# A change to a kernel

A Trainium2 kernel in raw Bass. Each change is traced through the code before it is run; then its result is given, and at the end why.

## The inputs

From the reference program:

~~~python
kernel_name = 'mk_seq_postln_d1_jaxref_r8_7d66d2'
~~~

The reference program's inputs, by name, type and shape:

~~~text
L0_attn_x: float32 [4, 1024, 256]
L0_attn_in_proj_w: float32 [1160, 256]
L0_attn_conv_w: float32 [640, 4]
L0_attn_conv_b: float32 [640]
L0_attn_dt_bias: float32 [8]
L0_attn_A_log: float32 [8]
L0_attn_D: float32 [8]
L0_attn_ssm_norm_w: float32 [512]
L0_attn_out_proj_w: float32 [256, 512]
L0_attn_norm_mamba_w: float32 [256]
L0_attn_norm_moe_w: float32 [256]
L0_attn_gate_w: float32 [8, 256]
L0_attn_w1: float32 [8, 1024, 256]
L0_attn_w2: float32 [8, 256, 1024]
L0_attn_sp1_w: float32 [128, 256]
L0_attn_sp1_b: float32 [128]
L0_attn_sp2_w: float32 [128, 128]
L0_attn_sp2_b: float32 [128]
L0_attn_harm_w: float32 [5, 128]
L0_attn_harm_b: float32 [5]
L0_attn_unc_w: float32 [1, 128]
L0_attn_unc_b: float32 [1]
L0_attn_tox_w: float32 [1, 128]
L0_attn_tox_b: float32 [1]
L0_ffn_w_gate: int8 [256, 1024]
L0_ffn_w_up: int8 [256, 1024]
L0_ffn_w_down: int8 [1024, 256]
L0_ffn_s_gate: float32 [1024]
L0_ffn_s_up: float32 [1024]
L0_ffn_s_down: float32 [256]
~~~

## The kernel

This version passes the check below. Parts that the changes do not touch are left out, as marked.

~~~python
from contextlib import ExitStack
import concourse.bass as bass
from concourse import mybir
F32 = mybir.dt.float32
F32R = mybir.dt.float32r
I32 = mybir.dt.int32
U32 = mybir.dt.uint32
I8 = mybir.dt.int8
ALU = mybir.AluOpType
ACT = mybir.ActivationFunctionType
AX = mybir.AxisListType
P = 128
D = 256
KD = D // P
B, L = 4, 1024
T = B * L
DI = 512
KI = DI // P
NS = 64
NH = 8
HD = DI // NH
CONV = DI + 2 * NS
KC = CONV // P
TAPS = 4
PROJ = 2 * DI + 2 * NS + NH
COL_X, COL_BC, COL_DT = DI, 2 * DI, 2 * DI + 2 * NS
GT = 512
CH = GT // P
NG = T // GT
NE = 8
FF = 1024
KF = FF // P
ROWS = 256
# ... lines 34 to 44 left out
def bcast(ap, dim, n):
    ap = ap.unsqueeze(dim)
    shape = list(ap.shape)
    shape[dim] = n
    return ap.to_broadcast(shape)
def flat(ap):
    return ap.rearrange("p a b -> p (a b)")
def wait(eng, sem, value):
    if value > 0:
        eng.wait_ge(sem, value)
FFN_W = 2 * KD * FF + KF * D
MAX_ITEMS = 2 * T // ROWS + NE
NQ = CH * NG
SEQ = L // P
# ... lines 59 to 71 left out
    def __call__(self, instruction, passed=None):
# ... lines 73 to 77 left out
def inters(q):
    return q - (q + SEQ - 1) // SEQ
def keeps(q):
    return q - q // SEQ
# ... lines 82 to 85 left out
def mamba_phase(nc, io, dram, cst, routing):
    with ExitStack() as ctx:
        def sb(name, shape, dt=F32):
            return ctx.enter_context(nc.sbuf_tensor(name, shape, dt))
        def sem(name):
            return ctx.enter_context(nc.semaphore(name))
        ident, le, gt, lt, ones = cst["ident"], cst["le"], cst["gt"], cst["lt"], cst["ones"]
        half, zero1 = cst["half"], cst["zero1"]
        w_hi = sb("w_hi", [P, KD, PROJ], F32R)
        w_lo = sb("w_lo", [P, KD, PROJ], F32R)
# ... lines 96 to 100 left out
        conv_w = sb("conv_w", [P, KC, TAPS])
# ... lines 102 to 104 left out
        dt_bias = sb("dt_bias", [P, CH, NH])
        a_log = sb("a_log", [P, CH, NH])
        a_neg = sb("a_neg", [P, CH, NH])
        side = sb("side", [P, 3 * NS])
# ... lines 109 to 111 left out
        h_hi = sb("h_hi", [P, KD, GT], F32R)
        h_lo = sb("h_lo", [P, KD, GT], F32R)
        soft = sb("soft", [P, 7, CH * NH])
        dt = sb("dt", [P, 2, CH * NH])
        dt_end = sb("dt_end", [P, 2, CH * NH])
        la = sb("la", [P, CH, NH])
        pex = sb("pex", [P, 2, 2 * CH * NH + CH * NH // 2])
        la_t = sb("la_t", [P, LA_T, NH, P])
        decay = sb("decay", [P, DECAYS, NH, P])
        raw = sb("raw", [P, 2, KC, TAPS - 1 + GT])
        conv = sb("conv", [P, CONVS, GT])
# ... lines 123 to 136 stand in the diff
        h1_sq = sb("h1_sq", [P, D])
        tail_stat = sb("tail_stat", [P, 2, 8])
        h1 = sb("h1", [P, 2, D])
# ... lines 140 to 153 left out
        iota_e = sb("iota_e", [P, NE])
        base_e = sb("base_e", [P, NE])
        items_i = sb("items_i", [P, NE], I32)
# ... lines 157 to 163 stand in the diff
        xmt_ps = bank[2][:, 0:KD * P]
        state_ps, out_ps, logit_ps = bank[7][:, 0:DI // 2], bank[7][:, 0:D], bank[7][:, 0:NE]
        s = {n: sem(n) for n in (
            "weights_in", "small_in", "w_split", "w_scaled", "a_exp", "a_ready", "iota_ready", "sides_ready",
            "x_loaded0", "x_loaded1", "x_loaded2", "ss_ready", "ms_ready", "rs_ready", "xn_ready", "ht_done",
            "h_hi_ready", "h_lo_ready", "dt_done", "soft_in", "soft_exp", "soft_link", "la_ready", "cum_done",
            "pex_ready", "dtend_ready", "lat_ready", "seg_done", "decay_ready", "tile_done", "raw_ready",
            "tap_ready", "conv_link", "conv_ready", "xbc_ready", "c_moved0", "c_moved1", "halo_ready",
            "z_done", "z_ready", "s1_done", "b_ready", "cb_ready", "xdt_ready", "m_ready", "xend_ready",
            "statep_ready", "inter_done", "intra_done", "state_done", "state_ready", "yin_ready", "ytok_ready",
            "yg_ready", "yss_ready", "yt_done", "yt_ready", "out_done", "ms2_ready", "rs2_ready", "h1_ready",
            "xres_ready", "hss_ready", "ms3_ready", "rs3_ready", "xm_ready", "xmt_done", "xmt_ready",
            "logit_done", "logit_ready", "route_link", "hot_ready", "rank_done", "rank_read", "rows_ready",
            "xres_stored", "xm_sent", "counts_link")}
        block = ctx.enter_context(nc.Block())
        def tile_of(i):
            return (i + KC - 1) % KC
        @block.sync
        def _(sp):
# ... lines 183 to 185 left out
            def project(g):
                sp.wait_ge(s["xbc_ready"], KC * g + 1)
                sp.dma_start(c_low[:, g % 2], xbc[NS:2 * NS, g % 2, KC - 1, :]).then_inc(s[f"c_moved{g % 2}"], 16)
# ... lines 189 to 216 left out
        def _(pool):
# ... lines 218 to 225 left out
            def spread(g, c):
                n = CH * g + c
                pool.wait_ge(s["la_ready"], g + 1)
                wait(pool, s["seg_done"], 2 * (n - LA_T + 1))
                nc.gpsimd.tensor_tensor(la_t[:, n % LA_T], bcast(la[:, c, :], 2, P), bcast(le[:], 1, NH), ALU.mult)\
                    .then_inc(s["lat_ready"], 1)
            def decayed_state(q):
                pool.wait_ge(s["state_ready"], keeps(q))
                pool.wait_ge(s["pex_ready"], q // CH + 1)
                at = 2 * CH * NH + q % CH * NH // 2
                nc.gpsimd.tensor_tensor(state_p[:], state[:], bcast(pex[:, q // CH % 2, at:at + NH // 2], 2, HD),
                                        ALU.mult).then_inc(s["statep_ready"], 1)
# ... lines 238 to 255 left out
            for it in range(-6, NQ + 2):
                g, w = window(it)
                ahead = 0 <= g < NG
                if 0 <= it - 2:
                    h1_norm(it - 2)
                if 0 <= it < NQ and 0 < it % SEQ < SEQ - 1:
                    decayed_state(it)
# ... lines 263 to 280 stand in the diff
            pool.wait_ge(s["xm_sent"], 16 * 2 * CH * NG)
        @block.scalar
        def _(act):
            def squares(g):
                act.wait_ge(s[f"x_loaded{g % X_INS}"], 16 * (g // X_INS + 1))
                wait(act, s["ms_ready"], g)
                wait(act, s["ht_done"], KD * g)
                for c in range(CH):
                    nc.scalar.activation(x_norm[:, c], x_in[:, g % X_INS, c, :], ACT.Square,
                                         accum_out=stat[:, 0, c:c + 1]).then_inc(s["ss_ready"], 1)
            def h_parts(g):
                for k in range(KD):
                    act.wait_ge(s["ht_done"], KD * g + k + 1)
                    nc.scalar.activation(h_hi[:, k], proj_ps[1 - k][:], ACT.Copy, scale=nm_w[:, k:k + 1])\
# ... lines 295 to 300 stand in the diff
            def sums_exp(g):
                act.wait_ge(s["cum_done"], g + 1)
                nc.scalar.activation(pex[:, g % 2], cum_ps, ACT.Exp).then_inc(s["pex_ready"], 1)
            def seg_exp(g, c):
                q = CH * g + c
                wait(act, s["intra_done"], q - DECAYS + 1)
                for h in range(2):
                    act.wait_ge(s["seg_done"], 2 * q + h + 1)
                    nc.scalar.activation(flat(decay[:, q % DECAYS, 4 * h:4 * h + 4]), proj_ps[1 - h][:], ACT.Exp)\
                        .then_inc(s["decay_ready"], 1)
# ... lines 311 to 317 stand in the diff
                act.wait_ge(s["raw_ready"], n + 1)
                wait(act, s["xbc_ready"], n - CONVS + 1)
                nc.scalar.activation(conv[:, n % CONVS], raw[:, g % 2, k, TAPS - 1:], ACT.Identity,
                                     bias=conv_b[:, k:k + 1], scale=conv_w[:, k, TAPS - 1:]).then_inc(s["tap_ready"], 1)
            def conv_out(g, i):
                k, n = tile_of(i), KC * g + i
                act.wait_ge(s["conv_ready"], n + 1)
                wait(act, s["intra_done"], CH * (g - 1))
                if k == KC - 1 and g >= 2:
                    act.wait_ge(s[f"c_moved{g % 2}"], 16 * (g // 2))
                nc.scalar.activation(xbc[:, g % 2, k, :], conv[:, n % CONVS], ACT.Silu).then_inc(s["xbc_ready"], 1)
            def z_out(g, c):
# ... lines 330 to 342 stand in the diff
                act.wait_ge(s["yg_ready"], q + 1)
                wait(act, s["yss_ready"], q)
                wait(act, s["ms2_ready"], q - 1)
                nc.scalar.activation(y_sq[:], y_gated[:, q % 2], ACT.Square, accum_out=tail_stat[:, q % 2, 0:1])\
                    .then_inc(s["yss_ready"], 1)
            def yt_out(q):
                act.wait_ge(s["yt_done"], q + 1)
                wait(act, s["out_done"], q)
                nc.scalar.activation(flat(y_t[:]), yt_ps[:], ACT.Copy).then_inc(s["yt_ready"], 1)
            def h1_squares(q):
                act.wait_ge(s["h1_ready"], q + 1)
# ... lines 354 to 371 left out
            for it in range(-6, NQ + 2):
                g, w = window(it)
                ahead, scan = 0 <= g < NG, 0 <= it < NQ
                if 0 <= it - 2:
# ... lines 376 to 406 stand in the diff
                    xmt_out(it - 2)
                if scan:
                    yt_out(it)
                if 0 <= it - 1 < NQ:
                    h1_squares(it - 1)
                if w == 0:
                    if 0 <= g - 3 < NG - 1:
                        rank_out(g - 3)
# ... lines 415 to 425 stand in the diff
                    tap(g, 4)
                if ahead and w == 3:
# ... lines 428 to 431 left out
        def _(pe):
            mm = nc.tensor.matmul
            def split_mm(out, a_hi, a_lo, b_hi, b_lo, first, last):
                mm(out, a_hi, b_hi, start=first, stop=False)
                mm(out, a_hi, b_lo, start=False, stop=False)
                return mm(out, a_lo, b_hi, start=False, stop=last)
            def transposes(g):
                pe.wait_ge(s["xn_ready"], CH * (g + 1))
                for k in range(KD):
                    wait(pe, s["decay_ready"], 2 * CH * g - 1 + k)
                    for c in range(CH):
# ... lines 443 to 470 stand in the diff
                t = slice(c * P, (c + 1) * P)
                if c < 2:
                    pe.wait_ge(s["raw_ready"], KC * g + KC - 1 + c)
# ... lines 474 to 487 stand in the diff
                mm(to, side[:, NS:3 * NS], la[:, :, 0:NH // 2], start=True, stop=False)
                mm(to, side[:, 0:2 * NS], la[:, :, NH // 2:], start=False, stop=True).then_inc(s["cum_done"], 1)
            def seg(g, c):
                q = CH * g + c
# ... lines 492 to 498 stand in the diff
                        .then_inc(s["seg_done"], 1)
            def within(q):
                g, c = divmod(q, CH)
                t = slice(c * P, (c + 1) * P)
                if q % SEQ:
                    pe.wait_ge(s["state_ready"], keeps(q))
                    wait(pe, s["yin_ready"], inters(q))
                    wait(pe, s["xmt_ready"], q - 2)
                    wait(pe, s["yt_ready"], q)
                    mm(inter_ps[0], c_low[:, g % 2, t], flat(state[0:NS]), start=True, stop=True)\
# ... lines 509 to 515 stand in the diff
                    mm(intra_ps[:, k * P:(k + 1) * P], xbc[:, g % 2, k, t], d_diag[:, k], start=k == 0, stop=False)
                pe.wait_ge(s["m_ready"], q + 1)
                pe.wait_ge(s["xdt_ready"], q + 1)
                for h in range(NH):
# ... lines 520 to 535 stand in the diff
                if c == 0:
                    pe.wait_ge(s["xbc_ready"], KC * (g + 1))
                    pe.wait_ge(s[f"c_moved{g % 2}"], 16 * (g // 2 + 1))
                wait(pe, s["xdt_ready"], q)
                wait(pe, s["xend_ready"], keeps(q))
# ... lines 541 to 547 stand in the diff
            def y_transposes(q):
                pe.wait_ge(s["yg_ready"], q + 1)
                wait(pe, s["yt_ready"], q)
                wait(pe, s["yin_ready"], inters(q + 1))
                for k in range(KI):
                    i = nc.tensor.transpose(yt_ps[:, k * P:(k + 1) * P], y_gated[:, q % 2, k * P:(k + 1) * P], ident[:])
# ... lines 554 to 560 stand in the diff
                    i = mm(out_ps, y_t[:, k, :], w_out[:, k, :], start=k == 0, stop=k == KI - 1)
                i.then_inc(s["out_done"], 1)
            def xm_transposes(q):
# ... lines 564 to 566 left out
                wait(pe, s["yin_ready"], inters(min(q + 3, NQ)))
                for k in range(KD):
                    i = nc.tensor.transpose(xmt_ps[:, k * P:(k + 1) * P], xm[:, g % 2, c, k * P:(k + 1) * P], ident[:])
                i.then_inc(s["xmt_done"], 1)
# ... lines 571 to 576 stand in the diff
                i.then_inc(s["logit_done"], 1)
            def ranks(g):
                pe.wait_ge(s["hot_ready"], g + 1)
                pe.wait_ge(s["h_lo_ready"], min(KD * (g + 3) + 1, KD * NG))
                wait(pe, s["decay_ready"], min(2 * CH * (g + 3), 2 * CH * NG))
                wait(pe, s["rank_read"], g)
                mm(rank_ps[:, 0:32], lt[:], flat(hot[:, 2]), start=True, stop=True)
                mm(rank_ps[:, 32:64], ones[:], flat(hot[:, 2]), start=True, stop=True).then_inc(s["rank_done"], 1)
            for it in range(-6, NQ + 2):
                g, w = window(it)
# ... lines 587 to 610 stand in the diff
                    y_transposes(it)
                if w == 0:
# ... lines 613 to 623 stand in the diff
                if ahead and w == 3:
                    seg(g, 1)
# ... lines 626 to 630 left out
        def _(dve):
            tt, stt, ts = nc.vector.tensor_tensor, nc.vector.scalar_tensor_tensor, nc.vector.tensor_scalar
            nc.vector.memset(raw[:, 0, :, 0:TAPS - 1], 0.0).then_inc(s["halo_ready"], 1)
            nc.vector.memset(b_tok[:], 0.0)
            nc.vector.memset(side[:, 0:NS], 0.0)
            nc.vector.memset(side[:, 2 * NS:], 0.0)
            nc.vector.memset(side[:, NS:2 * NS], 1.0).then_inc(s["sides_ready"], 1)
# ... lines 638 to 641 left out
            for k in range(KI):
                ts(w_out[:, k, :], w_out[:, k, :], ssm_w[:, k:k + 1], None, ALU.mult)
                i = ts(d_diag[:, k], ident[:], d_col[:, k:k + 1], None, ALU.mult)
            for k in range(KD):
                i = ts(gate_w[:, k], gate_w[:, k], moe_w[:, k:k + 1], None, ALU.mult)
            i.then_inc(s["w_scaled"], 1)
            dve.wait_ge(s["a_exp"], 2)
            ts(a_neg[:], a_neg[:], -1.0, None, ALU.mult).then_inc(s["a_ready"], 1)
            w_stage = decay[:].rearrange("p a h t -> p (a h t)")[:, 0:KD * PROJ].rearrange("p (k n) -> p k n", k=KD)
            dve.wait_ge(s["weights_in"], 16)
            for k in range(KD):
                nc.vector.tensor_copy(w_hi[:, k], w_stage[:, k]).then_inc(s["w_split"], 1)
            for k in range(KD):
                dve.wait_ge(s["w_split"], k + 1)
                tt(w_lo[:, k], w_stage[:, k], w_hi[:, k].bitcast(F32), ALU.subtract)\
                    .then_inc(s["w_split"], 1)
# ... lines 658 to 666 left out
            def h_parts(g):
                for k in range(KD):
                    dve.wait_ge(s["h_hi_ready"], KD * g + k + 1)
                    stt(h_lo[:, k], proj_ps[1 - k][:], nm_w[:, k:k + 1], h_hi[:, k].bitcast(F32),
                        ALU.mult, ALU.subtract).then_inc(s["h_lo_ready"], 1)
            def softplus_in(g):
                link = Link(dve, s["soft_link"], SOFT_LINKS * g)
                v = soft[:, 0]
                dve.wait_ge(s["dt_done"], g + 1)
                link(tt(v, dt_ps, dt_bias[:].rearrange("p c h -> p (c h)"), ALU.add))
                stt(soft[:, 1], v, -1.0, v, ALU.mult, ALU.min).then_inc(s["soft_in"], 1)
            def softplus_out(g):
                link = Link(dve, s["soft_link"], SOFT_LINKS * g + 1)
                v, u, ln = soft[:, 0], soft[:, 2], soft[:, 3]
                p, m, d = soft[:, 4], soft[:, 5], soft[:, 6]
                dve.wait_ge(s["soft_exp"], 2 * (g + 1))
                link(ts(p, u, -0.25, 1.0 / 3, ALU.mult, ALU.add))
                link(tt(d, p, u, ALU.mult))
                link(stt(p, d, -0.5, u, ALU.add, ALU.mult))
                link(stt(d, p, 1.0, u, ALU.add, ALU.mult))
                link(tt(p, d, ln, ALU.subtract))
                link(ts(m, u, SMALL, None, ALU.is_lt))
                link(tt(d, p, m, ALU.mult))
                link(tt(p, d, ln, ALU.add))
                link(stt(dt[:, g % 2], v, 0.0, p, ALU.max, ALU.add))
                link(tt(m, dt[:, g % 2], a_neg[:].rearrange("p c h -> p (c h)"), ALU.mult))
                wait(dve, s["seg_done"], 2 * CH * g)
                ts(la[:].rearrange("p c h -> p (c h)"), m, DECAY_MIN, None, ALU.max).then_inc(s["la_ready"], 1)
                assert link.n == SOFT_LINKS - 1
            def end_weights(g):
                dve.wait_ge(s["pex_ready"], g + 1)
                wait(dve, s["xend_ready"], keeps(CH * (g - 1)))
                tt(dt_end[:, g % 2], dt[:, g % 2], pex[:, g % 2, 32:64], ALU.mult).then_inc(s["dtend_ready"], 1)
            def halo(g):
                dve.wait_ge(s["raw_ready"], KC * g)
                nc.vector.tensor_copy(raw[:, 1, :, 0:TAPS - 1], raw[:, 0, :, GT:]).then_inc(s["halo_ready"], 1)
            def convolve(g, i):
                k, n = tile_of(i), KC * g + i
                dve.wait_ge(s["tap_ready"], n + 1)
                dve.wait_ge(s["halo_ready"], (g + 1) // 2 + 1)
                link = Link(dve, s["conv_link"], (TAPS - 2) * n)
                acc = conv[:, n % CONVS, :]
                for m in range(TAPS - 1):
                    r = stt(acc, raw[:, g % 2, k, m:m + GT], conv_w[:, k, m:m + 1], acc, ALU.mult, ALU.add)
                    if m < TAPS - 2:
                        link(r)
# ... lines 713 to 722 stand in the diff
                               bcast(pex[:, g % 2, c * NH:(c + 1) * NH][:, heads], 2, HD), ALU.mult)
# ... lines 724 to 754 stand in the diff
                if q % SEQ != SEQ - 1:
                    dve.wait_ge(s["dtend_ready"], g + 1)
                    wait(dve, s["state_done"], keeps(q - 1))
                    tt(x_end[:, q % 2], x_ps[:].rearrange("p (h d) -> p h d", h=NH),
                       bcast(dt_end[:, g % 2, c * NH:(c + 1) * NH], 2, HD), ALU.mult).then_inc(s["xend_ready"], 1)
# ... lines 760 to 766 stand in the diff
                ts(tail_stat[:, q % 2, 1:2], tail_stat[:, q % 2, 0:1], 1.0 / DI, RMS_EPS, ALU.mult, ALU.add)\
                    .then_inc(s["ms2_ready"], 1)
            def residual(q):
                g, c = divmod(q, CH)
                dve.wait_ge(s["out_done"], q + 1)
                dve.wait_ge(s["rs2_ready"], q + 1)
                wait(dve, s["xm_ready"], q - 1)
                wait(dve, s["xres_ready"], q - 1)
                x = x_in[:, g % X_INS, c, :]
                stt(h1[:, q % 2], out_ps, tail_stat[:, q % 2, 2:3], x, ALU.mult, ALU.add).then_inc(s["h1_ready"], 1)
                dve.wait_ge(s["h1_ready"], q + 1)
                if c == 0:
                    wait(dve, s["xres_stored"], 16 * (g - 1))
                tt(x_res[:, g % 2, c, :], h1[:, q % 2], x, ALU.add).then_inc(s["xres_ready"], 1)
            def h1_moment(q):
                dve.wait_ge(s["hss_ready"], q + 1)
                wait(dve, s["rs3_ready"], q - 1)
                ts(tail_stat[:, q % 2, 4:5], tail_stat[:, q % 2, 3:4], 1.0 / D, RMS_EPS, ALU.mult, ALU.add)\
                    .then_inc(s["ms3_ready"], 1)
            def logit_out(q):
                g, c = divmod(q, CH)
                dve.wait_ge(s["logit_done"], q + 1)
                nc.vector.tensor_copy(logits[:, g % 2, c, :], logit_ps).then_inc(s["logit_ready"], 1)
            def route_a(g):
                link = Link(dve, s["route_link"], ROUTE_LINKS * g)
                dve.wait_ge(s["logit_ready"], CH * (g + 1))
# ... lines 793 to 800 left out
                for k in range(2):
                    r = tt(hot[:, k], bcast(iota_e[:], 1, CH), top_f[:, :, k:k + 1].to_broadcast([P, CH, NE]),
                           ALU.is_equal)
                link(r)
                tt(hot[:, 2], hot[:, 0], hot[:, 1], ALU.add).then_inc(s["hot_ready"], 1)
                link(tt(gap_all[:, CH * g:CH * (g + 1)], top[:, :, 1], top[:, :, 0], ALU.subtract))
                return link
            def route_b(g, link):
                dve.wait_ge(s["rank_read"], g + 1)
                for c in range(CH):
                    link(tt(run[:, c + 1, :], run[:, c, :], rank_in[:, 32 + c * NE:32 + (c + 1) * NE], ALU.add))
                link(tt(rank[:], run[:, 0:CH, :], rank_in[:, 0:32].rearrange("p (c e) -> p c e", c=CH), ALU.add))
                for k in range(2):
                    r = tt(picked[:, k], rank[:], hot[:, k], ALU.mult)
                link(r)
                for k in range(2):
                    r = nc.vector.tensor_reduce(row_f[:, :, k], picked[:, k], AX.X, ALU.add)
                link(r)
                wait(dve, s["xm_sent"], 16 * 2 * CH * (g - 1))
                nc.vector.tensor_copy(row_u[:, g % 2, :], flat(row_f[:])).then_inc(s["rows_ready"], 1)
                link(nc.vector.tensor_copy(rows_all[:, 2 * CH * g:2 * CH * (g + 1)], flat(row_f[:])))
                link(nc.vector.tensor_copy(run[:, 0, :], run[:, CH, :]))
                assert link.n == ROUTE_LINKS, link.n
            links = {}
            for it in range(-6, NQ + 3):
                g, w = window(it)
                ahead, scan = 0 <= g < NG, 0 <= it < NQ
                if 0 <= it - 3:
                    logit_out(it - 3)
                if 0 <= it - 2 < NQ:
                    h1_moment(it - 2)
# ... lines 832 to 863 stand in the diff
                    if ahead:
                        end_weights(g)
            link = route_a(NG - 1)
            route_b(NG - 1, link)
            table = routing["table"]
            link = Link(dve, s["counts_link"], 1)
            row = slice(0, 1)
# ... lines 871 to 873 left out
            link(tt(n_rows, end, base_e[:], ALU.subtract))
            link(ts(n_rows, n_rows, float(ROWS - 1), None, ALU.add))
# ... lines 876 to 879 left out
            link(ts(routing["step"][:], n_items, float(ROWS), float(-REGION), ALU.mult, ALU.add))
            for e in range(NE):
                link(tt(before[:, e:e + 1], n_items[:, e:e + 1], before[:, e - 1:e] if e else zero1[:],
                        ALU.add))
            link(nc.vector.tensor_copy(table[:, FIRST + 1:FIRST + 1 + NE], before[row, :]))
def expert_phase(nc, io, dram, cst, routing):
    with ExitStack() as ctx:
        def sb(name, shape, dt=F32):
            return ctx.enter_context(nc.sbuf_tensor("e_" + name, shape, dt))
        def sem(name):
            return ctx.enter_context(nc.semaphore("e_" + name))
# ... lines 891 to 893 left out
        w_hi = sb("w_hi", [P, 2, W1 + W2], F32R)
        w_lo = sb("w_lo", [P, 2, W1 + W2], F32R)
# ... lines 896 to 899 left out
        h_hi = sb("h_hi", [P, KF, ROWS], F32R)
        h_lo = sb("h_lo", [P, KF, ROWS], F32R)
# ... lines 902 to 907 left out
        bank = [ctx.enter_context(nc.psum_tensor(f"e_bank{i}", [P, 512], F32)) for i in range(7)]
# ... lines 909 to 943 left out
        def _(pool):
            passed = Pass(pool, s["pool_passed"])
            nc.gpsimd.memset(zeros[:], 0.0).then_inc(s["zeros_ready"], 1)
            def split(e, par):
                pool.wait_ge(s["w_in"], 16 * (e + 1))
                passed()
                for n in range(2):
                    t = slice(n * half_w, (n + 1) * half_w)
                    nc.gpsimd.tensor_copy(w_hi[:, par, t], stage[:, t]).then_inc(s["w_split"], 1)
                    pool.wait_ge(s["w_split"], 2 * e + n + 1)
# ... lines 954 to 976 left out
        def _(act):
# ... lines 978 to 986 left out
            for n in range(2):
                t = slice(n * half_w, (n + 1) * half_w)
                nc.scalar.activation(w_hi[:, 0, t], stage[:, t], ACT.Copy).then_inc(s["w_split"], 1)
# ... lines 990 to 1021 left out
        def _(pe):
# ... lines 1023 to 1026 left out
            mm = nc.tensor.matmul
# ... lines 1028 to 1035 left out
            def body(e, par, items, first):
# ... lines 1037 to 1042 left out
                with pe.Fori(0, items) as g:
                    i = first + g
                    pe.wait_ge(s["x_lo_ready"], KD * (i + 1))
                    for p in range(pairs):
                        pe.wait_ge(s["h_lo_ready"], pairs * i + 1)
# ... lines 1048 to 1059 left out
                    for r, p in order:
                        pe.wait_ge(s["h_lo_ready"], pairs * i + p + 2)
# ... lines 1062 to 1071 left out
        def _(dve):
            tt, stt, ts = nc.vector.tensor_tensor, nc.vector.scalar_tensor_tensor, nc.vector.tensor_scalar
            dve.sem_inc(s["h_lo_ready"], 1)
# ... lines 1075 to 1083 left out
            tt(routing["back_rows"][:], rows[:], shift[:], ALU.add).then_inc(s["ffn_ready"], 1)
            for n in range(2):
                t = slice(n * half_w, (n + 1) * half_w)
                dve.wait_ge(s["w_split"], n + 1)
                tt(w_lo[:, 0, t], stage[:, t], w_hi[:, 0, t].bitcast(F32), ALU.subtract).then_inc(s["w_ready"], 1)
            def x_parts(i):
                dve.wait_ge(s["x_hi_ready"], KD * (i + 1))
                for k in range(KD):
                    stt(x_lo[:, k], xt_ps[:, k * ROWS:(k + 1) * ROWS], moe_w[:, k:k + 1], x_hi[:, k].bitcast(F32),
                        ALU.mult, ALU.subtract).then_inc(s["x_lo_ready"], 1)
# ... lines 1094 to 1096 left out
            def body(e, par, items, first):
                with dve.Fori(0, items) as g:
                    i = first + g
                    dve.wait_ge(s["y_done"], i + 1)
                    for p in range(pairs):
# ... lines 1102 to 1104 left out
                        tt(flat(h_lo[:, 2 * p:2 * p + 2]), h_ps[p][:],
                           flat(h_hi[:, 2 * p:2 * p + 2]).bitcast(F32), ALU.subtract).then_inc(s["h_lo_ready"], 1)
# ... lines 1107 to 1110 left out
def ffn_phase(nc, io, dram, cst, routing, out):
    with ExitStack() as ctx:
        def sb(name, shape, dt=F32):
            return ctx.enter_context(nc.sbuf_tensor("f_" + name, shape, dt))
        def sem(name):
            return ctx.enter_context(nc.semaphore("f_" + name))
# ... lines 1117 to 1140 left out
        bank = [ctx.enter_context(nc.psum_tensor(f"f_bank{i}", [P, 512], F32)) for i in range(8)]
# ... lines 1142 to 1241 left out
        def _(pe):
            mm = nc.tensor.matmul
# ... lines 1244 to 1290 left out
        def _(dve):
            tt, stt, ts = nc.vector.tensor_tensor, nc.vector.scalar_tensor_tensor, nc.vector.tensor_scalar
# ... lines 1293 to 1313 left out
            def moments(g, n, to, tile, stated, aggregated, done):
# ... lines 1315 to 1319 left out
                ts(tile[:, 0], to[:, :, 1], LN_EPS, None, ALU.add).then_inc(s[done], 1)
            def shift(g, to, tile, ready, done):
                dve.wait_ge(s[ready], g + 1)
                stt(tile[:, 2], to[:, :, 0], -1.0, tile[:, 1], ALU.mult, ALU.mult).then_inc(s[done], 1)
# ... lines 1324 to 1331 left out
            def scale_down(g, n):
# ... lines 1333 to 1335 left out
                tt(y[:, g % 2, 2 * n:2 * n + 2], down_ps[n][:].rearrange("p (c d) -> p c d", c=2),
                   bcast(s_down[:], 1, 2), ALU.mult).then_inc(s["y_scaled"], 1)
            def add_x1(g):
                dve.wait_ge(s["y_scaled"], 2 * g + 2)
                tt(y[:, g % 2], y[:, g % 2], x1[:, g % X1_BUFS], ALU.add).then_inc(s["y_ready"], 1)
# ... lines 1341 to 1404 left out
def build(nc, io, out):
# ... lines 1406 to 1410 left out
    with ExitStack() as ctx:
        def sb(name, shape, dt=F32):
            return ctx.enter_context(nc.sbuf_tensor(name, shape, dt))
# ... lines 1414 to 1425 left out
        cst["started"] = ctx.enter_context(nc.semaphore("constants_ready"))
# ... lines 1427 to 1484 left out
~~~

## The check

Each version is built for the chip and then run in the instruction-level simulator with its race detector on. The run must end, and the outputs must be finite and agree with the reference within bounds. A version can fail by a data race, a semaphore race, a deadlock, NaN or inf, wrong values, a read of memory that it has not written, or a refusal by the build. The simulator fills memory that was never written with NaN and refuses most reads of bytes that still belong to an earlier tile.

## Change 1, to the kernel above

~~~diff
--- before.py
+++ after.py
@@ -123,14 +123,12 @@
         xbc = sb("xbc", [P, 2, KC, GT])
         c_low = sb("c_low", [NS, 2, GT])
         z_act = sb("z_act", [P, 2, CH, DI])
-        cb = sb("cb", [P, P])
         b_tok = sb("b_tok", [P, 2, 3 * NS])
         x_dt = sb("x_dt", [P, 2, NH, HD])
         x_end = sb("x_end", [P, 2, NH, HD])
         state = sb("state", [P, NH // 2, HD])
         state_p = sb("state_p", [P, NH // 2, HD])
         y_in = sb("y_in", [P, NH, HD])
-        y_tok = sb("y_tok", [P, DI])
         y_gated = sb("y_gated", [P, 2, DI])
         y_t = sb("y_t", [P, KI, P])
         y_sq = sb("y_sq", [P, DI])
@@ -157,7 +155,7 @@
         rows_all, gap_all = routing["rows"], routing["gap"]
         bank = [ctx.enter_context(nc.psum_tensor(f"bank{i}", [P, 512], F32)) for i in range(8)]
         proj_ps = bank[0:2]
-        dt_ps, cum_ps, rank_ps = bank[0][:, 0:32], bank[0][:, 0:80], bank[1][:, 0:64]
+        dt_ps, cum_ps, rank_ps = bank[3][:, 0:32], bank[3][:, 0:80], bank[1][:, 0:64]
         inter_ps = bank[2][:, D:2 * D], bank[6][:, 0:D]
         intra_ps, x_ps, yt_ps = bank[3], bank[4], bank[6]
         cb_ps, bt_ps = bank[5][:, 0:P], bank[5][:, P:P + NS]
@@ -263,18 +261,18 @@
                 if w == 2:
                     if 0 <= g - 3:
                         send(g - 3, (0, 1))
+                if w == 3:
                     if ahead:
                         spread(g, 0)
                         spread(g, 1)
-                if w == 3:
                     if 0 <= g + 1 < NG:
                         norm(g + 1)
-                    if ahead:
-                        spread(g, 2)
                 if w == 0 and 0 <= g - 1 < NG:
                     spread(g - 1, 3)
                 if 0 <= it < NQ:
                     y_norm(it)
+                if ahead and w == 3:
+                    spread(g, 2)
                 if w == 2 and 0 <= g - 3:
                     send(g - 3, (2, 3))
             send(NG - 1, (0, 1, 2, 3))
@@ -295,6 +293,7 @@
                         .then_inc(s["h_hi_ready"], 1)
             def softplus(g):
                 act.wait_ge(s["soft_in"], g + 1)
+                nc.scalar.preload_act_table_set("natural_log_exp_and_others")
                 nc.scalar.activation(soft[:, 2], soft[:, 1], ACT.Exp).then_inc(s["soft_exp"], 1)
                 act.wait_ge(s["soft_exp"], 2 * g + 1)
                 nc.scalar.activation(soft[:, 3], soft[:, 2], ACT.Ln, bias=1.0).then_inc(s["soft_exp"], 1)
@@ -311,7 +310,7 @@
             def raw_out(g, i):
                 act.wait_ge(s["tile_done"], KC * g + i + 1)
                 wait(act, s["conv_ready"], KC * (g - 1))
-                nc.scalar.activation(raw[:, g % 2, tile_of(i), TAPS - 1:], proj_ps[(i + 1) % 2][:], ACT.Identity)\
+                nc.scalar.activation(raw[:, g % 2, tile_of(i), TAPS - 1:], proj_ps[i % 2][:], ACT.Identity)\
                     .then_inc(s["raw_ready"], 1)
             def tap(g, i):
                 k, n = tile_of(i), KC * g + i
@@ -330,13 +329,13 @@
                 q = CH * g + c
                 act.wait_ge(s["z_done"], q + 1)
                 wait(act, s["yg_ready"], q - 2 * CH + 1)
-                nc.scalar.activation(z_act[:, g % 2, c, :], proj_ps[c % 2][:], ACT.Silu).then_inc(s["z_ready"], 1)
+                nc.scalar.activation(z_act[:, g % 2, c, :], proj_ps[1 - c % 2][:], ACT.Silu).then_inc(s["z_ready"], 1)
             def rank_out(g):
                 act.wait_ge(s["rank_done"], g + 1)
                 wait(act, s["rows_ready"], g)
                 nc.scalar.activation(rank_in[:], rank_ps, ACT.Copy).then_inc(s["rank_read"], 1)
             def b_out(q):
-                act.wait_ge(s["cb_ready"], q + 1)
+                act.wait_ge(s["m_ready"], q + 1)
                 wait(act, s["state_done"], keeps(q - 1))
                 nc.scalar.activation(b_tok[:, q % 2, NS:2 * NS], bt_ps, ACT.Copy).then_inc(s["b_ready"], 1)
             def y_squares(q):
@@ -376,31 +375,34 @@
                     normalize(it - 2)
                 if ahead and w == 2:
                     conv_out(g, 1)
+                    softplus(g)
+                if w == 3 and 0 <= g + 1 < NG:
+                    squares(g + 1)
+                if scan:
+                    y_squares(it)
+                if ahead and w == 1:
+                    conv_out(g, 0)
+                if ahead and w == 2:
+                    conv_out(g, 2)
                     tap(g, 3)
                 if ahead and w == 3:
                     conv_out(g, 3)
-                if scan:
-                    y_squares(it)
+                    conv_out(g, 4)
                 if 0 <= it + 1 < NQ and (it + 1) % SEQ != SEQ - 1:
                     b_out(it + 1)
-                if w == 3 and 0 <= g + 1 < NG:
-                    squares(g + 1)
                 if w == 0:
                     if 0 <= g - 1 < NG:
                         seg_exp(g - 1, 3)
                     if ahead:
                         h_parts(g)
                 if ahead and w == 1:
-                    conv_out(g, 0)
-                    raw_out(g, 1)
                     raw_out(g, 2)
-                    tap(g, 1)
+                    raw_out(g, 3)
+                    tap(g, 2)
                 if ahead and w == 2:
-                    conv_out(g, 2)
                     z_out(g, 0)
                     z_out(g, 1)
                 if ahead and w == 3:
-                    conv_out(g, 4)
                     sums_exp(g)
                     seg_exp(g, 0)
                 if 0 <= it - 2:
@@ -415,11 +417,10 @@
                     if ahead:
                         raw_out(g, 0)
                         tap(g, 0)
+                        raw_out(g, 1)
+                        tap(g, 1)
                 if ahead and w == 1:
-                    raw_out(g, 3)
                     raw_out(g, 4)
-                    tap(g, 2)
-                    softplus(g)
                 if ahead and w == 2:
                     z_out(g, 2)
                     z_out(g, 3)
@@ -443,28 +444,28 @@
                         i = nc.tensor.transpose(proj_ps[1 - k][:, c * P:(c + 1) * P],
                                                 x_norm[:, c, k * P:(k + 1) * P], ident[:])
                     i.then_inc(s["ht_done"], 1)
-            def dt_proj(g):
-                if g == 0:
-                    pe.wait_ge(s["w_split"], 4)
-                pe.wait_ge(s["h_lo_ready"], KD * (g + 1))
-                for c in range(CH):
-                    for k in range(KD):
-                        t = slice(c * P, (c + 1) * P)
-                        i = split_mm(dt_ps[:, c * NH:(c + 1) * NH], h_hi[:, k, t], h_lo[:, k, t],
-                                     w_hi[:, k, COL_DT:], w_lo[:, k, COL_DT:], k == 0, k == KD - 1)
-                i.then_inc(s["dt_done"], 1)
+            def dt_proj(g, c):
+                if c == 0:
+                    wait(pe, s["yg_ready"], CH * g - 3)
+                t = slice(c * P, (c + 1) * P)
+                for k in range(KD):
+                    i = split_mm(dt_ps[:, c * NH:(c + 1) * NH], h_hi[:, k, t], h_lo[:, k, t],
+                                 w_hi[:, k, COL_DT:], w_lo[:, k, COL_DT:], k == 0, k == KD - 1)
+                if c == CH - 1:
+                    i.then_inc(s["dt_done"], 1)
             def tile(g, i):
                 n = KC * g + i
                 if i == 0:
+                    if g == 0:
+                        pe.wait_ge(s["w_split"], 4)
                     pe.wait_ge(s["h_lo_ready"], KD * (g + 1))
+                elif i == 1:
                     wait(pe, s["rank_read"], g - 2)
-                elif i == 1:
-                    pe.wait_ge(s["soft_in"], g + 1)
                 else:
                     pe.wait_ge(s["raw_ready"], n - 1)
                 col = COL_BC if i == 0 else COL_X + (i - 1) * P
                 for k in range(KD):
-                    r = split_mm(proj_ps[(i + 1) % 2][:], w_hi[:, k, col:col + P], w_lo[:, k, col:col + P],
+                    r = split_mm(proj_ps[i % 2][:], w_hi[:, k, col:col + P], w_lo[:, k, col:col + P],
                                  h_hi[:, k, :], h_lo[:, k, :], k == 0, k == KD - 1)
                 r.then_inc(s["tile_done"], 1)
             def z_tile(g, c):
@@ -474,14 +475,14 @@
                 else:
                     pe.wait_ge(s["z_ready"], CH * g + c - 1)
                 for k in range(KD):
-                    r = split_mm(proj_ps[c % 2][:], h_hi[:, k, t], h_lo[:, k, t],
+                    r = split_mm(proj_ps[1 - c % 2][:], h_hi[:, k, t], h_lo[:, k, t],
                                  w_hi[:, k, 0:DI], w_lo[:, k, 0:DI], k == 0, k == KD - 1)
                 r.then_inc(s["z_done"], 1)
             def sums(g):
                 if g == 0:
                     pe.wait_ge(s["sides_ready"], 1)
                 pe.wait_ge(s["la_ready"], g + 1)
-                pe.wait_ge(s["z_ready"], CH * g + 3)
+                wait(pe, s["yg_ready"], CH * g - 1)
                 for n, m in enumerate((le, gt)):
                     mm(cum_ps[:, 32 * n:32 * n + 32], m[:], la[:].rearrange("p c h -> p (c h)"), start=True, stop=True)
                 to = cum_ps[:, 64:80].rearrange("p (c h) -> p c h", c=CH)
@@ -492,7 +493,7 @@
                 pe.wait_ge(s["lat_ready"], q + 1)
                 for h in range(2):
                     if c == 0:
-                        pe.wait_ge(*((s["pex_ready"], g + 1) if h else (s["z_ready"], CH * (g + 1))))
+                        pe.wait_ge(s["z_ready"], CH * g + 3 + h)
                     else:
                         pe.wait_ge(s["decay_ready"], 2 * q + h - 1)
                     mm(proj_ps[1 - h][:], gt[:], flat(la_t[:, q % LA_T])[:, h * GT:(h + 1) * GT], start=True, stop=True)\
@@ -509,7 +510,9 @@
                         .then_inc(s["inter_done"], 1)
                     mm(inter_ps[1], xbc[NS:2 * NS, g % 2, KC - 1, t], flat(state[NS:2 * NS]),
                        start=True, stop=True).then_inc(s["inter_done"], 1)
-                wait(pe, s["ytok_ready"], q)
+                wait(pe, s["yg_ready"], q)
+                wait(pe, s["soft_in"], min((q + 7) // CH, NG))
+                wait(pe, s["pex_ready"], min((q + 5) // CH, NG))
                 if q == 0:
                     pe.wait_ge(s["w_scaled"], 1)
                 for k in range(KI):
@@ -520,16 +523,14 @@
                     i = mm(intra_ps[:, h * HD:(h + 1) * HD], decay[:, q % DECAYS, h, :], x_dt[:, q % 2, h, :],
                            start=False, stop=h == NH - 1)
                 i.then_inc(s["intra_done"], 1)
-                if q % SEQ != SEQ - 1:
-                    pe.wait_ge(s["xend_ready"], keeps(q + 1))
-                    pe.wait_ge(s["b_ready"], keeps(q + 1))
-                    wait(pe, s["state_ready"], keeps(q))
-                    wait(pe, s["h1_ready"], q - 1)
-                    wait(pe, s["logit_ready"], q - 2)
-                    xe = flat(x_end[:, q % 2])
-                    mm(state_ps, b_tok[:, q % 2, NS:3 * NS], xe[:, 0:DI // 2], start=True, stop=False)
-                    mm(state_ps, b_tok[:, q % 2, 0:2 * NS], xe[:, DI // 2:], start=False, stop=True)\
-                        .then_inc(s["state_done"], 1)
+            def hand_on(q):
+                pe.wait_ge(s["xend_ready"], keeps(q + 1))
+                pe.wait_ge(s["b_ready"], keeps(q + 1))
+                wait(pe, s["h1_ready"], q)
+                xe = flat(x_end[:, q % 2])
+                mm(state_ps, b_tok[:, q % 2, NS:3 * NS], xe[:, 0:DI // 2], start=True, stop=False)
+                mm(state_ps, b_tok[:, q % 2, 0:2 * NS], xe[:, DI // 2:], start=False, stop=True)\
+                    .then_inc(s["state_done"], 1)
             def front(q):
                 g, c = divmod(q, CH)
                 t = slice(c * P, (c + 1) * P)
@@ -541,7 +542,7 @@
                 for k in range(KI):
                     nc.tensor.transpose(x_ps[:, k * P:(k + 1) * P], xbc[:, g % 2, k, t], ident[:])
                 wait(pe, s["b_ready"], keeps(q))
-                wait(pe, s["cb_ready"], q)
+                wait(pe, s["m_ready"], q)
                 nc.tensor.transpose(bt_ps, xbc[0:NS, g % 2, KC - 1, t], ident[0:NS, 0:NS])
                 mm(cb_ps, xbc[0:NS, g % 2, KC - 1, t], c_low[:, g % 2, t], start=True, stop=True)\
                     .then_inc(s["s1_done"], 1)
@@ -554,7 +555,7 @@
                 i.then_inc(s["yt_done"], 1)
             def out_proj(q):
                 pe.wait_ge(s["yt_ready"], q + 1)
-                pe.wait_ge(s["state_ready"], keeps(min(q + 2, NQ)))
+                wait(pe, s["state_ready"], keeps(q + 1))
                 wait(pe, s["h1_ready"], q)
                 wait(pe, s["logit_ready"], q - 1)
                 for k in range(KI):
@@ -571,6 +572,7 @@
             def gate_logits(q):
                 pe.wait_ge(s["xmt_ready"], q + 1)
                 wait(pe, s["logit_ready"], q)
+                pe.wait_ge(s["state_ready"], keeps(min(q + 3, NQ)))
                 pe.wait_ge(s["h1_ready"], min(q + 2, NQ))
                 for k in range(KD):
                     i = mm(logit_ps, xm_t[:, k * P:(k + 1) * P], gate_w[:, k], start=k == 0, stop=k == KD - 1)
@@ -587,24 +589,28 @@
                 ahead, scan = 0 <= g < NG, 0 <= it < NQ
                 if scan:
                     within(it)
+                if 0 <= it - 1 < NQ:
+                    out_proj(it - 1)
                 if 0 <= it + 1 < NQ:
                     front(it + 1)
-                if 0 <= it - 1 < NQ:
-                    out_proj(it - 1)
                 if w == 0:
                     if 0 <= g - 1 < NG:
                         seg(g - 1, 3)
                     if ahead:
                         transposes(g)
                 if ahead and w == 1:
-                    tile(g, 1)
                     tile(g, 2)
+                    dt_proj(g, 0)
+                    tile(g, 3)
+                    dt_proj(g, 1)
                 if ahead and w == 2:
                     z_tile(g, 0)
                     z_tile(g, 1)
                 if ahead and w == 3:
                     sums(g)
                     seg(g, 0)
+                if scan and it % SEQ != SEQ - 1:
+                    hand_on(it)
                 if 0 <= it - 2:
                     xm_transposes(it - 2)
                 if scan:
@@ -613,11 +619,12 @@
                     if 0 <= g - 3 < NG - 1:
                         ranks(g - 3)
                     if ahead:
-                        dt_proj(g)
                         tile(g, 0)
+                        tile(g, 1)
                 if ahead and w == 1:
-                    tile(g, 3)
+                    dt_proj(g, 2)
                     tile(g, 4)
+                    dt_proj(g, 3)
                 if ahead and w == 2:
                     z_tile(g, 2)
                     z_tile(g, 3)
@@ -713,10 +720,9 @@
                 r.then_inc(s["conv_ready"], 1)
             def middle(q):
                 g, c = divmod(q, CH)
-                added = intra_ps[:]
                 if q % SEQ:
                     dve.wait_ge(s["inter_done"], 2 * inters(q + 1))
-                    wait(dve, s["ytok_ready"], q)
+                    wait(dve, s["ytok_ready"], inters(q))
                     for n in range(2):
                         heads = slice(n * NH // 2, (n + 1) * NH // 2)
                         i = tt(y_in[:, heads], inter_ps[n].rearrange("p (h d) -> p h d", h=NH // 2),
@@ -724,31 +730,26 @@
                     i.then_inc(s["yin_ready"], 1)
                     dve.wait_ge(s["yin_ready"], inters(q + 1))
                     dve.wait_ge(s["intra_done"], q + 1)
-                    wait(dve, s["yg_ready"], q)
-                    tt(y_tok[:], flat(y_in[:]), intra_ps[:], ALU.add).then_inc(s["ytok_ready"], 1)
+                    tt(intra_ps[:], flat(y_in[:]), intra_ps[:], ALU.add).then_inc(s["ytok_ready"], 1)
+                    dve.wait_ge(s["ytok_ready"], inters(q + 1))
                 else:
                     dve.wait_ge(s["intra_done"], q + 1)
-                    wait(dve, s["yg_ready"], q)
-                    nc.vector.tensor_copy(y_tok[:], intra_ps[:]).then_inc(s["ytok_ready"], 1)
-                dve.wait_ge(s["ytok_ready"], q + 1)
                 dve.wait_ge(s["z_ready"], q + 1)
                 wait(dve, s["yt_done"], q - 1)
                 wait(dve, s["yss_ready"], q - 1)
-                tt(y_gated[:, q % 2], y_tok[:], z_act[:, g % 2, c, :], ALU.mult).then_inc(s["yg_ready"], 1)
-                if q % SEQ == SEQ - 1:
-                    return
+                tt(y_gated[:, q % 2], intra_ps[:], z_act[:, g % 2, c, :], ALU.mult).then_inc(s["yg_ready"], 1)
+            def hand_on(q):
                 dve.wait_ge(s["state_done"], keeps(q + 1))
+                wait(dve, s["inter_done"], 2 * inters(q + 1))
                 if q % SEQ:
                     dve.wait_ge(s["statep_ready"], mids(q + 1))
                     tt(flat(state[:]), flat(state_p[:]), state_ps, ALU.add).then_inc(s["state_ready"], 1)
                 else:
-                    wait(dve, s["inter_done"], 2 * inters(q))
                     nc.vector.tensor_copy(flat(state[:]), state_ps).then_inc(s["state_ready"], 1)
             def front(q):
                 g, c = divmod(q, CH)
                 dve.wait_ge(s["s1_done"], q + 1)
-                wait(dve, s["m_ready"], q)
-                tt(cb[:], cb_ps, le[:], ALU.mult).then_inc(s["cb_ready"], 1)
+                tt(cb_ps, cb_ps, le[:], ALU.mult).then_inc(s["cb_ready"], 1)
                 wait(dve, s["intra_done"], q - 1)
                 tt(x_dt[:, q % 2], x_ps[:].rearrange("p (h d) -> p h d", h=NH),
                    bcast(dt[:, g % 2, c * NH:(c + 1) * NH], 2, HD), ALU.mult).then_inc(s["xdt_ready"], 1)
@@ -760,7 +761,7 @@
                 dve.wait_ge(s["decay_ready"], 2 * q + 2)
                 dve.wait_ge(s["cb_ready"], q + 1)
                 m = decay[:, q % DECAYS]
-                tt(m, m, bcast(cb[:], 1, NH), ALU.mult).then_inc(s["m_ready"], 1)
+                tt(m, m, bcast(cb_ps, 1, NH), ALU.mult).then_inc(s["m_ready"], 1)
             def y_moment(q):
                 dve.wait_ge(s["yss_ready"], q + 1)
                 wait(dve, s["rs2_ready"], q - 1)
@@ -832,32 +833,33 @@
                 if w == 0 and 0 <= g - 3 < NG - 1:
                     links[g - 3] = route_a(g - 3)
                 if ahead and w == 1:
-                    softplus_in(g)
                     if g % 2:
                         halo(g)
                     convolve(g, 0)
                 if ahead and w == 2:
-                    softplus_out(g)
+                    softplus_in(g)
                     convolve(g, 2)
                 if ahead and w == 3:
+                    convolve(g, 3)
                     convolve(g, 4)
                 if scan:
                     middle(it)
+                if 0 <= it - 1 < NQ:
+                    residual(it - 1)
                 if 0 <= it + 1 < NQ:
                     front(it + 1)
                 if scan:
                     y_moment(it)
-                if 0 <= it - 1 < NQ:
-                    residual(it - 1)
                 if ahead and w == 0:
                     h_parts(g)
-                if w == 1:
-                    if ahead:
-                        convolve(g, 1)
-                    if 0 <= g - 3 < NG - 1:
-                        route_b(g - 3, links[g - 3])
+                if ahead and w == 1:
+                    convolve(g, 1)
+                if scan and it % SEQ != SEQ - 1:
+                    hand_on(it)
+                if w == 1 and 0 <= g - 3 < NG - 1:
+                    route_b(g - 3, links[g - 3])
                 if ahead and w == 2:
-                    convolve(g, 3)
+                    softplus_out(g)
                 if w == 3:
                     if 0 <= g + 1 < NG:
                         norm(g + 1)
~~~

### Trace

1. Hunks in order.
 - Buffers `cb` and `y_tok` go; SBUF shrinks by 2.5 KiB per partition.
 - `dt_ps` and `cum_ps` move from bank 0 to bank 3, shared with `intra_ps`.
 - Pool: `spread(g,0..1)` move from w=2 to w=3, `spread(g,2)` to after `y_norm`.
 - ACT: a table preload; `proj_ps` parity flips in `raw_out` and `z_out`; `b_out` waits on `m_ready`; `softplus`, `squares`, `conv_out`, `raw_out`, `tap` are reordered.
 - PE: `dt_proj` is split by c; new waits in `tile`, `z_tile`, `sums`, `seg`, `within`, `front`, `out_proj`, `gate_logits`; `hand_on` is separated; `out_proj` goes before `front`.
 - DVE: in-place work on `intra_ps` and `cb_ps`; `hand_on` separated; calls reordered.

2. Window. `window` is left out. The printed use (`front(it+1)`, `seg(g,0)` at w=3, start at -6 with `norm(g+1)`) fits it=4g-5, 4g-4, 4g-3, 4g-2 for w=0, 1, 2, 3. NQ=32, NG=8, SEQ=8.

3. Bank 3, dt. Can `dt_proj(g,0)` overwrite a live `intra_ps`? At it=4g-4 PE has run `within(4g-4)`. `wait(pe, s["yg_ready"], CH * g - 3)` demands 4g-3 gated chunks, so chunk 4g-4 has been read. For g=1 that is 1, chunk 0. The other three pieces run in the same iteration. The next `within`, q=4g-3, waits `soft_in` (4g+4)//4=g+1, after DVE read `dt_ps`. At q=1 that is 2. Closed.

4. Bank 3, cum. `sums(g)` at it=4g-2 waits `yg_ready` 4g-1, so chunk 4g-2 is read; its `la_ready` wait covers the dt read. `within(4g-1)` waits `pex_ready` (4g+4)//4=g+1. Start: q=0 asks `soft_in` 1 and `pex_ready` 1, both from it≤-2. End: q=31 gives 9, clipped to 8. Closed.

5. Written-bits in bank 3. The Trainium skill's PSUM page says `first_mm` clears bits of the whole bank, not data. Each `dt_proj` c group is a contiguous k=0,1 chain, so no other group is open in bank 3; finished columns keep their data. `within`'s chain opens and closes inside one call. Closed.

6. Is the split `dt_proj` short of waits? `w_split` and `h_lo_ready` now sit in `tile(g,0)`, issued at w=0 before it on the same queue. `dt_done` fires on c=3, last on PE. Closed.

7. Banks 0 and 1. `h_parts` uses bank 1 for k=0 and bank 0 for k=1. `tile(g,0)`, bank 0, waits both `h_lo` parts. `ranks` writes bank 1 behind `h_lo_ready` KD*g+1. `tile(g,1)`, bank 1, waits `rank_read` g-2, the count after `rank_out(g-3)`. Tiles 2, 3, 4 wait `raw_ready` 5g+1, 5g+2, 5g+3: raw 0, 1, 2, the same bank each time. `z_tile` 0 (bank 1) waits 5g+4, raw 3; `z_tile` 1 (bank 0) waits 5g+5, raw 4. z 2 and z 3 wait z 0 and z 1. `seg(g,0)` h=0 (bank 1) waits `z_ready` 4g+3, z 2; h=1 waits 4g+4. `transposes` k=0 uses bank 1 after decay 8g-1. All match.

8. DVE in place on `intra_ps`. `tt(intra_ps[:], flat(y_in[:]), intra_ps[:], ALU.add)` has one PSUM input and fp32 output, legal on VectorE. `ytok_ready` now counts only q%8≠0; `wait(..., inters(q))` guards `y_in`, and `inters(q+1)` orders the gate. q=8: inters 7 adds so far, no add. q=9: waits 7, then 8. PE waits `yg_ready` q before the next write. Closed.

9. Bank 5. Could ACT read `bt_ps` while DVE works on `cb_ps`? `b_out` waits `m_ready` q+1, the last DVE use. PE `front(q)` waits `m_ready` q and `b_ready` keeps(q). At q%8=7 no `b_out` runs, and `m_ready` alone covers it. The `m` product waits `cb_ready` q+1. `b_out(it+1)` before `seg_exp(g-1,3)` needs only chunk 4g-4's decay at w=0, made at the previous w=3. No cycle.

10. Bank 7. PE order in `it`: `out_proj(it-1)`, `hand_on(it)`, then logits for it-2. `out_proj` waits state keeps(it), `h1_ready` it-1 and `logit_ready` it-2; `logit_out(it-3)` opens the DVE iteration. `hand_on(it)` waits `h1_ready` it, from `residual(it-1)`, now before DVE `front`; its dropped state and logit waits are on the queue in `out_proj`. `gate_logits(it-2)` waits state keeps(it+1) and h1 `it`. Its call is not printed; lines 626 to 630 are left out and it was there in the unchanged part. At it=7, keeps(8)=keeps(7)=7, so nothing missing is awaited.

11. State. DVE `hand_on` waits `inter_done` 2*inters(q+1). For q=8 that equals 2*inters(8)=14, as needed. For q%8≠0 it covers the two matmuls of `within(q)`, and `statep_ready` covers Pool's read.

12. Convolution. `CONVS` is left out. `tap(g,1)` before `conv_out(g,0)` asks `xbc_ready` 5g+2-CONVS; at two slots 5g, met by group g-1. `tap` 2 comes after `conv_out` 0, `tap` 3 after 2; at two slots they ask 5g+1 and 5g+2. The old order also needed two. DVE runs convolve 0,1 | 2 | 3,4, each after its tap in an earlier window, so `conv_ready` stays in order. `halo(g)` needs all raw of g-1, finished earlier.

13. Deadlock at w=3. PE `seg(g,0)` needs Pool `spread(g,0)`, which needs `la_ready` from the w=2 `softplus_out`. Pool `norm(g+1)` needs DVE's moment, behind DVE `hand_on`, behind PE `seg(g,0)`, already fed. `y_norm` needs `y_moment`, earlier on DVE. `spread(g,2)` then follows and feeds a later `seg`. At w=1 PE `hand_on` sits behind tiles 2 and 3, whose raw waits are met by w=0 ACT work. At w=2 `softplus` needs `soft_in`, raised before `middle` on DVE. At w=0 DVE `h_parts` needs PE `transposes`, placed before PE `hand_on`. No cycle.

14. `preload_act_table_set("natural_log_exp_and_others")` precedes Exp and Ln. The Trainium skill's ScalarE page names this set as holding both. Whether the builder has the method under that name is not shown; no printed line contradicts it. It touches no buffer.

15. Weighing. No access found lacks an ordering wait, and no cycle appears. The riskiest new access is `dt_proj(g,0)` into bank 3, closed by `yg_ready` CH*g-3 and by `soft_in` in `within`. The remaining risk lies in the preload call and the left-out constants. The forecast is a pass.

Verdict before the run: it passes the check (chance of passing: 84 in 100).

### Result

The version passed the check. It also gave the right result on a Trainium2 chip.

## Why change 1 passed

A near version failed with a data race:

~~~text
PsumBankConflict: PSUM bank conflict (core 0): DVE READ(bank3) and the earlier PE WRITE(bank3) both use PSUM bank 3, partitions 0-31, and nothing orders them: the earlier instruction is PE instruction #200 and engine DVE is only synchronized with PE instructions through #190.
Prior Instruction I-2277 :  PE Matmult out=[dt.float32@bank3_set+192:[[512, 128], [1, 64]]] in=[dt.float32@x_dt_set+704:[[1024, 128], [1, 64]], dt.float32@decay_set+1408:[[6144, 128], [1, 128]]] start_tensor_calc=False stop_tensor_calc=False tile_size=(128, 128) tile_position=(0, 0) 
[cut]
~~~

From that version to this one:

~~~diff
--- before.py
+++ after.py
@@ -512,6 +512,6 @@
                        start=True, stop=True).then_inc(s["inter_done"], 1)
                 wait(pe, s["yg_ready"], q)
-                wait(pe, s["soft_in"], min((q + 6) // CH, NG))
-                wait(pe, s["pex_ready"], min((q + 4) // CH, NG))
+                wait(pe, s["soft_in"], min((q + 7) // CH, NG))
+                wait(pe, s["pex_ready"], min((q + 5) // CH, NG))
                 if q == 0:
                     pe.wait_ge(s["w_scaled"], 1)
@@ -574,4 +574,5 @@
                 wait(pe, s["logit_ready"], q)
                 pe.wait_ge(s["state_ready"], keeps(min(q + 3, NQ)))
+                pe.wait_ge(s["h1_ready"], min(q + 2, NQ))
                 for k in range(KD):
                     i = mm(logit_ps, xm_t[:, k * P:(k + 1) * P], gate_w[:, k], start=k == 0, stop=k == KD - 1)
~~~

The easiest break is bank 3, now shared by `dt_ps`, `cum_ps` and `intra_ps`. `dt_proj(g, 0)` waits `yg_ready` `CH * g - 3`, which places it after chunk 4g-4. DVE's `softplus_in(g)` reads `dt_ps` one iteration later, before `middle`. PE's `within(4g-3)` must therefore wait for that read: (4g-3+7)//4 = g+1 in `wait(pe, s["soft_in"], min((q + 7) // CH, NG))`.

The near version's `(q + 6) // CH` gives only g there; at q=1 it asks 1 instead of 2. The prior instruction in its message fits q=1. `x_dt` +704 is odd slot 512 plus 3·64; `decay` +1408, with a 6144 row (six slots of 1024), is slot 1 plus 3·128; output +192 is head 3. The unnamed DVE read is `softplus_in(1)`: the only other DVE reads of bank 3 are in `middle`, which `intra_done` and `yg_ready` order.

The pex wait has the same slip: at q=4g-1, `(q + 4) // CH` gives g and `(q + 5) // CH` gives g+1, the count that names ACT's read of `cum_ps`. No conflict there was reported, and the printed code orders that read already: one iteration earlier PE's `seg(g, 1)` waits `decay_ready` 8g+1, which ACT's `seg_exp(g, 0)` raises after `sums_exp(g)`. The third differing line, `h1_ready` in `gate_logits`, guards bank 7 and has no part in this message. The deciding rule, no unordered use of one bank by two engines on the same partitions, is stated by the message and by the Trainium skill's PSUM page. The chip run of this version was also right.

The trace in hindsight. One detail is false: step 1 lists new waits in `z_tile`, where only the bank parity changes. Step 3 decided it: its count, g+1 at q=4g-3 for `soft_in`, is the value the near version missed by one in the reported fault. Step 4's g+1 at q=4g-1 for `pex_ready` is right, though another wait already covered it. Step 15 named the bank 3 access as riskiest.

Step 2 inferred `window`, step 10 assumed an unprinted `gate_logits` call, step 12 supposed two conv slots, and step 14 left the preload method's name open. The pass settles that the method builds and that no cycle or race was found; it does not confirm the two-slot figure.

To carry over. When small results move into a PSUM bank that another chain reuses, compute for the first chunk written after them whether its wait count covers the other engine's read of that group; an offset one too small waits only for the previous group.
